# A change to a kernel

A Trainium2 kernel in raw Bass. Each change is traced through the code before it is run; then its result is given, and at the end why.

## The inputs

The reference program's inputs, by name, type and shape:

~~~text
x: float32 [3125, 256]
src: int32 [103125]
dst: int32 [103125]
edge_attr_8: float32 [103125, 8]
edge_weight: float32 [103125]
L0_gnn_Wq: float32 [256, 256]
L0_gnn_Wk: float32 [256, 256]
L0_gnn_Wv: float32 [256, 256]
L0_gnn_Wo: float32 [256, 256]
L0_ffn_router_w1: float32 [256, 128]
L0_ffn_router_b1: float32 [128]
L0_ffn_router_w2: float32 [128, 6]
L0_ffn_router_b2: float32 [6]
L0_ffn_expert_w1: float32 [6, 256, 256]
L0_ffn_expert_b1: float32 [6, 256]
L0_ffn_expert_w2: float32 [6, 256, 256]
L0_ffn_expert_b2: float32 [6, 256]
L0_ffn_expert_w3: float32 [6, 256, 256]
L0_ffn_expert_b3: float32 [6, 256]
L1_gnn_weight: float32 [256, 256]
L1_gnn_attn_l: float32 [4, 64]
L1_gnn_attn_r: float32 [4, 64]
L1_ffn_Wr: float32 [256, 8]
L1_ffn_br: float32 [8]
L1_ffn_W1: float32 [8, 256, 256]
L1_ffn_b1: float32 [8, 256]
L1_ffn_g1: float32 [8, 256]
L1_ffn_be1: float32 [8, 256]
L1_ffn_m1: float32 [8, 256]
L1_ffn_v1: float32 [8, 256]
L1_ffn_W2: float32 [8, 256, 256]
L1_ffn_b2: float32 [8, 256]
L1_ffn_g2: float32 [8, 256]
L1_ffn_be2: float32 [8, 256]
L1_ffn_m2: float32 [8, 256]
L1_ffn_v2: float32 [8, 256]
L1_ffn_Wo: float32 [8, 256, 256]
L1_ffn_bo: float32 [8, 256]
L2_gnn_W: float32 [2, 128, 256]
L2_gnn_b: float32 [2, 128]
L2_gnn_a: float32 [2, 256]
L2_ffn_weight: float32 [256, 256]
L2_ffn_bias: float32 [256]
L3_gnn_W: float32 [256, 256]
L3_gnn_b: float32 [256]
L3_ffn_gamma: float32 [256]
L3_ffn_beta: float32 [256]
L3_ffn_Wr: float32 [256, 8]
L3_ffn_br: float32 [8]
L3_ffn_W1: float32 [8, 256, 512]
L3_ffn_b1: float32 [8, 512]
L3_ffn_W2: float32 [8, 512, 256]
L3_ffn_b2: float32 [8, 256]
~~~

## The kernel

This version passes the check below. Parts that the changes do not touch are left out, as marked.

~~~python
import concourse.bass as bass
from concourse import mybir
from contextlib import ExitStack
fp32 = mybir.dt.float32
i32 = mybir.dt.int32
bf16 = mybir.dt.bfloat16
ALU = mybir.AluOpType
ACT = mybir.ActivationFunctionType
AX = mybir.AxisListType
P = 128
N = 3125
F = 256
E = 103125
TILES = -(-N // P)
# ... lines 15 to 22 left out
    def sb(self, name, shape, dt=fp32):
        return self.ctx.enter_context(self.nc.sbuf_tensor(f"{self.name}_{name}", shape, dt))
    def ps(self, name, shape, dt=fp32):
        return self.ctx.enter_context(self.nc.psum_tensor(f"{self.name}_{name}", shape, dt))
    def sem(self, name):
        self.sems.append(self.nc.alloc_semaphore(f"{self.name}_{name}"))
        return self.sems[-1]
# ... lines 30 to 37 left out
    return bass.IndirectOffsetOnAxis(ap=ap, axis=0)
# ... lines 39 to 46 left out
        ident = s.sb("ident", [P, P])
        w = s.sb("w", [P, 2, row])
        bias = s.sb("bias", [P, row]) if bias_dram is not None else None
# ... lines 50 to 59 left out
        prod = s.sb("prod", [P, F]) if dots else None
# ... lines 61 to 64 left out
            same = s.sb("same", [P, 2, 2, P])
# ... lines 66 to 82 left out
        stored = [s.sem(f"stored{v}") for v in range(2)]
# ... lines 84 to 281 left out
MIX = 4
def moe_phase(nc, name, ident_dram, left, right, x_dram, mixed_dram, out_dram, router, gate, w1, hidden_act, w2, w3, b3,
              beside, inner_norm=None):
    Ex, _, H = w1.shape
    MB = H // P
# ... lines 287 to 290 left out
    with ExitStack() as ctx:
        s = Scope(nc, ctx, name)
        ident = s.sb("ident", [P, P])
# ... lines 294 to 316 left out
        score = s.sb("score", [P, TILES, MIX])
# ... lines 318 to 331 left out
        acc = s.sb("acc", [P, GROUP, F])
        before = s.sb("before", [P, Ex, Ex])
# ... lines 334 to 340 left out
        total = s.sb("total", [P, TILES])
        if gate != "softmax":
            sel = s.sb("sel", [P, TILES, Ex])
            over = s.sb("over", [P, TILES, Ex, Ex])
            same = s.sb("same", [P, TILES, Ex, Ex])
# ... lines 346 to 369 left out
        shifted = s.sem("shifted")
# ... lines 371 to 380 left out
        stored = s.sem("stored")
# ... lines 382 to 408 left out
        with nc.Block() as block:
# ... lines 410 to 448 left out
            def _(act):
# ... lines 450 to 453 left out
                for g in range(GROUPS):
# ... lines 455 to 470 left out
                    if routed:
                        for i, (t0, t1) in enumerate(halves):
                            act.wait_ge(router_hidden, 2 * g + i + 1)
                            act.activation(rh[:, t0 * P:t1 * P], pA[:, i, 0:(t1 - t0) * P], ACT.Relu,
                                           bias=rb1[:, 0:1]).then_inc(router_act, 1)
# ... lines 476 to 710 left out
SLABS = 3
ROW = F + 4
TARGET_ROW, CHOICE, AHEAD, SHARE = F, F + 1, F + 2, F + 3
def sparse_moe_phase(nc, name, ident_dram, before_dram, x_dram, out_dram, sorted_dram, router, gate, w1, act_1, b1,
                     w2, b2, w3, b3, inner_norm=None, slab=None, clear=None):
    Ex, _, H = w1.shape
    MB = H // P
# ... lines 718 to 720 left out
    BLOCKS = TILES + Ex
# ... lines 722 to 727 left out
    with ExitStack() as ctx:
        s = Scope(nc, ctx, name)
        ident = s.sb("ident", [P, P])
# ... lines 731 to 766 left out
        prior = s.sb("prior", [P, Ex, Ex])
# ... lines 768 to 771 left out
        over_all = s.sb("over", [P, GROUP, Ex, Ex])
        same_all = s.sb("same", [P, GROUP, Ex, Ex])
# ... lines 774 to 786 left out
        ends = s.sb("ends", [P, Ex])
# ... lines 788 to 796 left out
        rows_of = s.sb("rows_of", [P, Ex], i32)
        total = s.sb("total", [P, 1], i32)
# ... lines 799 to 807 left out
        numbered_all = s.sb("numbered", [P, GROUP, Ex])
# ... lines 809 to 844 left out
        shifted = s.sem("shifted")
# ... lines 846 to 862 left out
        pool_waited = s.sem("pool_waited")
# ... lines 864 to 871 left out
        weights = [(wa[:, e], w1[e].rearrange("(k p) n -> p k n", p=P)) for e in range(Ex)]
# ... lines 873 to 885 left out
        def blocks_of(eng, run, loaded=None):
            for e in range(Ex):
# ... lines 888 to 890 left out
                first = eng.value_load(first_block[0:1, e:e + 1], min_val=0, max_val=BLOCKS - 1)
# ... lines 892 to 903 left out
        with nc.Block() as block:
            @block.sync
            def _(sp):
# ... lines 907 to 961 left out
                sp.wait_ge(weights_loaded, 16 * len(weights))
# ... lines 963 to 967 left out
            def _(pool):
# ... lines 969 to 978 left out
                pool.sem_inc(xs_turned, 1)
                pool.sem_inc(plain_ready, 1)
                pool.sem_inc(xs_read, 1)
                pool.dma_start(primed[:], ident_dram[0:1, :]).then_inc(ys_stored, 16)
                def wait_apart(sem, value):
                    pool.wait_ge(sem, value)
                    pool.sem_inc(pool_waited, 1)
# ... lines 986 to 1002 left out
                pool.sem_inc(all_added, 1)
            @block.scalar
            def _(act):
                act.wait_ge(pool_set, 1)
                act.wait_ge(const_loaded, 16 * len(consts))
                def exponentials(g):
                    for i in range(exps):
                        act.wait_ge(shifted, exps * g + i + 1)
                        act.activation(ex_all[:, 0:size(g)], z2_all[:, 0:size(g)], ACT.Exp).then_inc(exp_ready, 1)
                for step in range(PARTS + 1):
                    if step < PARTS:
                        n = size(step)
                        for i in range(norms):
                            act.wait_ge(var_ready, norms * step + i + 1)
                            act.activation(std[:, 0:n], mv[:, 0:n, 1], ACT.Sqrt, bias=epsb[:, 0:1]).then_inc(std_ready, 1)
                    if step > 0 and (not slab or step == PARTS - 2):
                        exponentials(step - 1)
                    if step < PARTS:
# ... lines 1021 to 1023 left out
                        act.activation(all_xT[:, :, 0:n * P].rearrange("p k (t n) -> p t k n", n=P),
                                       pX[:, 0:2 * n * P].rearrange("p (t k n) -> p t k n", k=2, n=P),
                                       ACT.Copy).then_inc(xT_ready, 1)
                        if routed:
                            for i, (t0, t1) in enumerate(halves(step)):
                                act.wait_ge(router_hidden, HALVES[step] + i + 1)
                                act.activation(rh[:, t0 * P:t1 * P], pA[i][:, 0:(t1 - t0) * P], ACT.Relu,
                                               bias=rb1[:, 0:1]).then_inc(router_act, 1)
# ... lines 1032 to 1034 left out
                act.wait_ge(weights_loaded, 16 * len(weights))
                act.wait_ge(plan_ready, 1)
                def run(e, b):
                    for j in range(HID):
                        act.wait_ge(hidden_product, b * HID + (j + 1))
                        if j < MB:
                            to, bias = h1[:, j, :], ha[:, e, j:j + 1]
                        else:
                            to, bias = h2[:, j - MB, :], hb[:, e, j - MB:j - MB + 1]
                        act.activation(to, pA[j][:, 0:PAIR], act_1, bias=bias).then_inc(hidden_ready, 1)
                blocks_of(act, run)
            @block.tensor
            def _(pe):
# ... lines 1048 to 1124 left out
                def turn():
# ... lines 1126 to 1153 left out
                pe.wait_ge(weights_loaded, 16 * len(weights))
# ... lines 1155 to 1159 left out
            def _(dve):
                def norm(g):
# ... lines 1162 to 1164 left out
                    for i in range(norms):
# ... lines 1166 to 1178 left out
                        if i == 1:
                            dve.drain()
                            every = [P, n, F]
                            mine = xn[:, of_part(g), 0:F]
# ... lines 1183 to 1188 left out
                def choose(g):
                    mine, n = of_part(g), size(g)
                    wide, pairs = [P, n, Ex], [P, n, Ex, Ex]
                    z, z2, ex, top, both = (v[:, 0:n] for v in (z_all, z2_all, ex_all, top_all, both_all))
                    over, same, numbered = (v[:, 0:n] for v in (over_all, same_all, numbered_all))
# ... lines 1194 to 1199 left out
                    for i in range(exps):
                        dve.tensor_reduce(top, z, AX.X, ALU.max)
                        dve.drain()
                        dve.tensor_tensor(z2, z, over_experts(top), ALU.subtract).then_inc(shifted, 1)
# ... lines 1204 to 1245 left out
                def put(g):
                    mine, n = of_part(g), size(g)
# ... lines 1248 to 1359 left out
                def weigh(e):
                    number_of = side[:, :, TARGET_ROW - F]
                    dve.tensor_scalar(outside[:], number_of, 0.0, beyond[:, 0:1], ALU.is_equal, ALU.mult)
                    dve.tensor_scalar(inside[:], number_of, -1.0, float(NP - 1), ALU.mult, ALU.add)
                    dve.tensor_scalar(is_first[:], side[:, :, CHOICE - F:CHOICE - F + 1], float(e), None, ALU.is_equal)
# ... lines 1365 to 1381 left out
                dve.tensor_scalar(aimed[:], beyond[:, 0:1].to_broadcast([P, 2]), float(NP - 1), None, ALU.add)
                dve.drain()
                dve.wait_ge(weights_loaded, 16 * len(weights))
# ... lines 1385 to 1387 left out
def ffn0(nc, a, x, out, by_expert, clear):
    p = "L0_ffn_"
    sparse_moe_phase(nc, "ffn0", a["ident"], a["before"], x, out, by_expert[0:6 * REGION, :],
                     (a[p + "router_w1"], a[p + "router_b1"], a[p + "router_w2"], a[p + "router_b2"]),
                     "softmax_top2_softmax", a[p + "expert_w1"], ACT.Relu, a[p + "expert_b1"],
                     a[p + "expert_w2"], a[p + "expert_b2"], a[p + "expert_w3"], a[p + "expert_b3"], clear=clear)
def ffn1(nc, a, left, right, x, mixed, out, beside):
    p = "L1_ffn_"
    moe_phase(nc, "ffn1", a["ident"], left, right, x, mixed, out, (a[p + "Wr"], a[p + "br"]), "softmax", a[p + "W1"],
              [(ACT.Relu, *(a[p + n + str(i)] for n in ("b", "g", "be", "m", "v"))) for i in (1, 2)],
              a[p + "W2"], a[p + "Wo"], a[p + "bo"], beside)
def ffn3(nc, a, x, slab, out, by_expert):
    p = "L3_ffn_"
    sparse_moe_phase(nc, "ffn3", a["ident"], a["before"], x, out, by_expert, (a[p + "Wr"], a[p + "br"]),
                     "top2_softmax", a[p + "W1"], ACT.Gelu, a[p + "b1"], None, None, a[p + "W2"], a[p + "b2"],
# ... lines 1403 to 1409 stand in the diff
N_EXTRA, EXTRA_BASE = 0, 1
NODE, START, DEGREE, TARGET = 0, 1, 2, 3
EDGE_ROWS = -(-E // P)
BUCKETS = P
HEADS = 8
HD = F // HEADS
MSG = HEADS * (HD + 1)
STATE = MSG + HEADS
EDGE = 1 + HEADS
BIG = 1e30
SCALE = float(HD) ** 0.5
ALL_BODIES = TILES * MAIN + 2 * SETS + SETS
def find_edges(nc, s, perm, edges_dram, edges):
    slot = s.sb("edge_slot", [P, SLOTS])
# ... lines 1424 to 1427 left out
    def gather(pool):
        pool.iota(slot[:], [[1, SLOTS]], base=0, channel_multiplier=0, allow_small_or_imprecise_dtypes=True)\
            .then_inc(slot_set, 1)
        for k in range(TILES):
            pool.indirect_dma_start(out=edges[:, k].rearrange("p s c -> p (s c)"), out_offset=None, in_=edges_dram,
                                    in_offset=rows_at(perm[:, k, START:START + 1])).then_inc(edges_loaded[k // GROUP], 16)
    def compute(dve, g):
        if g == 0:
            dve.tensor_copy(degree[:], perm[:, 0:TILES, DEGREE])
            dve.wait_ge(slot_set, 1)
            dve.drain()
        mine = slice(g * GROUP, (g + 1) * GROUP)
        dve.tensor_tensor(pen[:], slot[:].rearrange("p (a s) -> p a s", a=1).to_broadcast([P, GROUP, SLOTS]),
                          degree[:, mine].rearrange("p (t a) -> p t a", a=1).to_broadcast([P, GROUP, SLOTS]), ALU.is_ge)
        dve.drain()
# ... lines 1443 to 1448 stand in the diff
        dve.drain()
    return gather, compute
def front_phase(nc, name, a, ends_dram, keys_dram, order_dram, perm, counts, natural, place, main_bodies, edges, kv_dram,
                q_dram):
    with ExitStack() as ctx:
        s = Scope(nc, ctx, name)
        before = s.sb("before", [P, P])
        ones = s.sb("ones", [P, P])
        apart = s.sb("apart", [P, P])
        shift = s.sb("shift", [P, P])
        corner = s.sb("corner", [P, P])
        ends = s.sb("ends", [P, EDGE_ROWS], i32)
        endsf = s.sb("endsf", [P, EDGE_ROWS])
# ... lines 1462 to 1475 left out
        run = s.sb("run", [P, BUCKETS, TILES])
        keys = run[:].bitcast(i32).rearrange("p b k -> p (b k)").rearrange("p (k b) -> p k b", b=P)
        mine = s.sb("mine", [P, BUCKETS])
        total = s.sb("total", [P, BUCKETS])
# ... lines 1480 to 1489 left out
        ident = s.sb("ident", [P, P])
# ... lines 1491 to 1499 left out
        og = [s.sb(f"og{v}", [P, GROUP, 3 * MSG]) for v in range(2)]
        p_order = s.ps("p_order", [P, 512])
        p_next, p_count = p_order[:, 0:P], p_order[:, P:3 * P]
        tp = s.ps("tp", [P, 3 * 512])
# ... lines 1504 to 1528 left out
        stored = [s.sem(f"stored{v}") for v in range(2)]
# ... lines 1530 to 1532 left out
        with nc.Block() as block:
            @block.sync
            def _(sp):
                sp.dma_start(ends[:], across(ends_dram, EDGE_ROWS)).then_inc(ends_loaded, 16)
# ... lines 1537 to 1539 left out
                sp.dma_start(ident[:], a["ident"]).then_inc(const_loaded, 16)
# ... lines 1541 to 1550 left out
            def _(pool):
# ... lines 1552 to 1576 left out
                pool.partition_all_reduce(most[:], degf[:], P, bass.bass_isa.ReduceOp.max).then_inc(most_ready, 1)
# ... lines 1578 to 1580 left out
            def _(act):
                def deviate(g):
                    act.wait_ge(var_ready, g + 1)
                    act.activation(std[:], mv[:, :, 1], ACT.Sqrt, bias=epsb[:, 0:1]).then_inc(std_ready, 1)
                def copy_turned(g):
# ... lines 1586 to 1588 left out
                    act.activation(xT[g % 2][:].rearrange("p t k n -> p (t k n)"), tp[:, 0:2 * GROUP * P],
                                   ACT.Copy).then_inc(xT_ready, 1)
                def take(g, t):
                    at = g * GROUP + t
                    act.wait_ge(product_ready, at + 1)
                    if t == 0 and g >= 2:
                        act.wait_ge(stored[g % 2], 32 * (g // 2))
                    to = og[g % 2][:, t, :].rearrange("p (h d) -> p h d", d=HD + 1)
                    act.activation(to[:, :, 0:HD], po[at % 2][:, 0:3 * F].rearrange("p (h d) -> p h d", d=HD),
                                   ACT.Copy).then_inc(tile_out, 1)
# ... lines 1599 to 1602 left out
                for g in range(GROUPS):
# ... lines 1604 to 1616 left out
                    act.dma_start(rows(kv_dram, g, GROUP * P), og[g % 2][:, :, 0:2 * MSG]).then_inc(stored[g % 2], 16)
                    act.dma_start(rows(q_dram, g, GROUP * P), og[g % 2][:, :, 2 * MSG:3 * MSG]).then_inc(stored[g % 2], 16)
                for v in range(2):
                    act.wait_ge(stored[v], 32 * len(range(v, GROUPS, 2)))
            @block.tensor
            def _(pe):
                def turn(g):
# ... lines 1624 to 1667 left out
            def _(dve):
# ... lines 1669 to 1743 left out
                dve.scalar_tensor_tensor(offset[:], offset[:], -1.0, total[:], ALU.add, ALU.subtract)
# ... lines 1745 to 1747 left out
                for g in range(GROUPS):
# ... lines 1749 to 1754 left out
                    dve.tensor_reduce(rankf[:, tiles_of(g)], of.rearrange("p b k -> p k b"), AX.X, ALU.add)
# ... lines 1756 to 1770 left out
                dve.tensor_scalar(workf[:, 0:TILES], most[:], float(R - 1), float(R), ALU.add, ALU.max)
                dve.drain()
                dve.tensor_scalar(workf[:, TILES:ALL_TILES], workf[:, TILES:ALL_TILES], float(R - 1), None, ALU.add)
# ... lines 1774 to 1776 left out
                dve.tensor_scalar(bodies[:], bodies[:], R.bit_length() - 1, None, ALU.logical_shift_right)
                dve.drain()
                table = counts[:].rearrange("p (k c) -> p k c", c=2)
                dve.tensor_scalar(main_bodies[:], bodies[:, 0:TILES], float(MAIN), None, ALU.min)
                dve.tensor_scalar(table[:, :, N_EXTRA], bodies[0:1, :], float(MAIN), 0.0, ALU.subtract, ALU.max)
# ... lines 1782 to 1784 left out
                dve.tensor_tensor_scan(sumf[0:1, :], onesf[0:1, 0:ALL_TILES], workf[0:1, :], 0.0, ALU.mult, ALU.add)
                dve.drain()
                dve.tensor_tensor(sumf[0:1, :], sumf[0:1, :], workf[0:1, :], ALU.subtract)
                dve.drain()
                dve.tensor_copy(table[:, :, EXTRA_BASE], sumf[0:1, :])
                dve.drain().then_inc(done, 1)
                dve.wait_ge(done, 1)
                scale(4)
                for g in range(GROUPS):
                    mark_unused(dve, g)
def attention_phase(nc, name, a, perm, main_bodies, edges, kv_dram, q_dram, state_dram):
    with ExitStack() as ctx:
        s = Scope(nc, ctx, name)
        q = s.sb("q", [P, TILES, MSG])
# ... lines 1799 to 1808 stand in the diff
        ones = s.sb("ones", [P, TILES])
        ends = s.sb("ends", [P, TILES])
        past = all_got[:].rearrange("p s r f -> p (s r f)")[:, 0:ALL_BODIES * TILES]\
# ... lines 1812 to 1862 stand in the diff
                def wait_apart(sem, value):
# ... lines 1864 to 1925 stand in the diff
                    dve.tensor_scalar(groups[:], groups[:], SETS.bit_length() - 1, None, ALU.logical_shift_right)
                    dve.tensor_reduce(tile[:], past[:], AX.X, ALU.add)
                    dve.drain()
                    dve.tensor_tensor(past[:], past[:], over(main_bodies[:], every, "p (a t) -> p a t", a=1), ALU.mult)
                    dve.drain()
                    dve.tensor_reduce(turn[:], past[:], AX.X, ALU.add)
# ... lines 1932 to 2002 stand in the diff
        record = s.sb("record", [P, 4], i32)
        own = s.sb("own", [P, MSG])
        state = s.sb("state", [P, STATE])
        edgef = s.sb("edgef", [P, 1])
        endf = s.sb("endf", [P, 1])
        edge = s.sb("edge", [P, 1], i32)
        taken = s.sb("taken", [P, 1])
        pen = s.sb("pen", [P, 1])
        one_edge = s.sb("one_edge", [P, EDGE], i32)
        row = s.sb("row", [P, 2 * MSG])
        prod = s.sb("prod", [P, MSG])
        score = s.sb("score", [P, 2, HEADS])
        top = s.sb("top", [P, HEADS])
# ... lines 2016 to 2022 left out
        shifted = s.sem("shifted")
        weight_ready = s.sem("weight_ready")
        tile_done = s.sem("tile_done")
        stored = s.sem("stored")
        pool_waited = s.sem("pool_waited")
        def slots(eng, body):
            total = eng.value_load(counts[0:1, (ALL_TILES - 1) * 2 + EXTRA_BASE:(ALL_TILES - 1) * 2 + EXTRA_BASE + 1],
                                   min_val=0, max_val=E)
            with eng.If(total > 0):
                with eng.Fori(0, TILES) as t:
                    n = eng.value_load(counts[0:1, bass.ds(t * 2 + N_EXTRA, 1)], min_val=0, max_val=E)
                    base = eng.value_load(counts[0:1, bass.ds(t * 2 + EXTRA_BASE, 1)], min_val=0, max_val=E)
                    with eng.If(n > 0):
                        body(t, n, base)
        with nc.Block() as block:
            @block.gpsimd
            def _(pool):
                def tile(t, n, base):
                    pool.wait_ge(record_ready, t + 1)
                    pool.sem_inc(pool_waited, 1)
                    pool.indirect_dma_start(out=own[:], out_offset=None, in_=q_dram,
                                            in_offset=rows_at(record[:, NODE:NODE + 1])).then_inc(own_loaded, 16)
                    pool.dma_start(state[:], state_dram[bass.ds(t * P, P), :]).then_inc(state_loaded, 16)
                    with pool.Fori(0, n * R) as i:
                        at = base * R + i + 1
                        pool.wait_ge(edge_ready, at)
                        pool.sem_inc(pool_waited, 1)
                        pool.indirect_dma_start(out=one_edge[:], out_offset=None, in_=edges_dram,
                                                in_offset=rows_at(edge[:, 0:1])).then_inc(edge_loaded, 16)
                        pool.wait_ge(edge_loaded, at * 16)
                        pool.sem_inc(pool_waited, 1)
# ... lines 2054 to 2056 left out
                    pool.sem_inc(pool_waited, 1)
                    pool.dma_start(state_dram[bass.ds(t * P, P), :], state[:]).then_inc(stored, 16)
                    pool.wait_ge(stored, t * 16 + 16)
                slots(pool, tile)
            @block.scalar
            def _(act):
                def tile(t, n, base):
                    with act.Fori(0, n * R) as i:
                        at = base * R + i + 1
                        act.wait_ge(shifted, at)
                        act.activation(weight[:].rearrange("p a h -> p (a h)"), score[:].rearrange("p a h -> p (a h)"),
                                       ACT.Exp).then_inc(weight_ready, 1)
                slots(act, tile)
            @block.vector
            def _(dve):
                sums = state[:, 0:MSG].rearrange("p (h d) -> p h d", h=HEADS)
                peak = state[:, MSG:STATE]
                def over(ap, n):
                    return ap.rearrange("p (h a) -> p h a", a=1).to_broadcast([P, HEADS, n])
                def tile(t, n, base):
# ... lines 2077 to 2086 left out
                    with dve.Fori(0, n * R) as i:
# ... lines 2088 to 2108 left out
                        dve.drain().then_inc(shifted, 1)
# ... lines 2110 to 2144 left out
DENSE = 22
LATE = TILES - DENSE
# ... lines 2147 to 2150 left out
def find_slots(nc, s, natural, links_dram, slots, cell_at, cell_of):
# ... lines 2152 to 2157 left out
    late = slice(DENSE, TILES)
# ... lines 2159 to 2163 left out
    source = s.sb("source", [P, LATE, SLOTS])
# ... lines 2165 to 2232 left out
def add_cells(s, tables, cell_at, cell_of, rounds):
    added = [[s.sem(f"cells_added{j}_{t}") for t in range(LATE)] for j in range(2)]
    pool_waited = s.sem("cells_waited")
    def run(pool):
        issued = [0, 0]
        for i, j in rounds:
            for t in range(LATE):
                if issued[j] > 0:
                    pool.wait_ge(added[j][t], issued[j] * 16)
                    pool.sem_inc(pool_waited, 1)
# ... lines 2243 to 2246 left out
        for j in range(2):
            for t in range(LATE):
                if issued[j] > 0:
                    pool.wait_ge(added[j][t], issued[j] * 16)
                    pool.sem_inc(pool_waited, 1)
    return run
def table_phase(nc, name, a, slots, count_rows, weight_slabs, xt_dram, left, right_rows, beside):
# ... lines 2254 to 2260 left out
    with ExitStack() as ctx:
        s = Scope(nc, ctx, name)
        ident = s.sb("ident", [P, P])
# ... lines 2264 to 2302 left out
        with nc.Block() as block:
            @block.sync
            def _(sp):
                sp.dma_start(ident[:], a["ident"]).then_inc(const_loaded, 16)
# ... lines 2307 to 2320 left out
            def _(pool):
                pool.iota(iota[:], [[1, P]], base=0, channel_multiplier=0, allow_small_or_imprecise_dtypes=True)
                pool.drain().then_inc(pool_set, 1)
                pool.sem_inc(pairs_summed, AHEAD)
                pool.sem_inc(row_read, 1)
                pool.sem_inc(row_stored, 16)
                pool.sem_inc(slab_stored, 32)
# ... lines 2328 to 2335 left out
            def _(dve):
# ... lines 2337 to 2346 left out
                def pick(i):
                    dve.tensor_copy(picked[:], slots[:, :, bass.ds(i * 2, 2), :]).then_inc(slots_picked, 1)
# ... lines 2349 to 2397 left out
            def _(act):
                def read(i, v):
                    act.wait_ge(slab_stored, i * 16 + 16)
                    for c in range(CHUNKS):
# ... lines 2402 to 2405 left out
                        act.activation(weight_slab[v][:, :, at].rearrange("p n (b r) -> p n b r", b=2),
                                       of[:, BOTH:2 * BOTH], ACT.Copy).then_inc(pairs_read, 1)
# ... lines 2408 to 2413 left out
                act.sem_inc(pairs_read, 2)
                all_pairs(act, read)
def spill_phase(nc, name, perm, counts, src_dram, weight_dram, count_table, weight_table):
    with ExitStack() as ctx:
# ... lines 2418 to 2426 left out
        edge = s.sb("edge", [P, 1], i32)
        source = s.sb("source", [P, 1], i32)
# ... lines 2429 to 2438 left out
        pool_waited = s.sem("pool_waited")
        def rows_at(ap):
            return bass.IndirectOffsetOnAxis(ap=ap, axis=0)
        def slots(eng, body):
            total = eng.value_load(counts[0:1, (ALL_TILES - 1) * 2 + EXTRA_BASE:(ALL_TILES - 1) * 2 + EXTRA_BASE + 1],
                                   min_val=0, max_val=E)
# ... lines 2445 to 2451 left out
        with nc.Block() as block:
            @block.gpsimd
            def _(pool):
                def tile(t, n, base):
                    with pool.Fori(0, n * R) as i:
                        at = base * R + i + 1
                        pool.wait_ge(edge_ready, at)
                        pool.sem_inc(pool_waited, 1)
# ... lines 2460 to 2515 left out
def edge_phase(nc, name, h, number, cells_of, x_dram, out_dram):
    HEADS = 2
    HD = F // HEADS
# ... lines 2519 to 2521 left out
    BLOCKS = -(-TILES // PASSES)
    BANKS = -(-BLOCKS * HEADS // PER)
    passes = [(b, min(b + BLOCKS, TILES)) for b in range(0, TILES, BLOCKS)]
    with ExitStack() as ctx:
# ... lines 2526 to 2533 left out
        fade = s.sb("fade", [P, TILES, HEADS])
        steep = [s.sb(f"steep{v}", [P, BLOCKS * P]) for v in range(HEADS)]
        edge = [s.sb(f"edge{v}", [P, BLOCKS * P]) for v in range(HEADS)]
# ... lines 2537 to 2540 left out
        fade_ready = s.sem("fade_ready")
# ... lines 2542 to 2553 left out
        out_ready = s.sem("out_ready")
        stored = s.sem("stored")
        def rows_of(dram, b0, b1):
            return dram[b0 * P:b1 * P, :].rearrange("(k p) n -> p k n", p=P)
        with nc.Block() as block:
# ... lines 2559 to 2579 left out
            def _(act):
                act.activation(fade[:], h[:, :, F + HEADS:F + 2 * HEADS], ACT.Exp, scale=-0.2).then_inc(fade_ready, 1)
                act.wait_ge(rows_ready, 1)
                for n, (b0, b1) in enumerate(passes):
                    w = (b1 - b0) * P
                    with act.Fori(0, GROUPS) as g:
                        for k in range(GROUP):
# ... lines 2587 to 2589 left out
                            for v in range(HEADS):
                                act.wait_ge(exps_used, (g * GROUP + (n * TILES + k)) * HEADS + (v + 1))
                                act.activation(steep[v][:, 0:w], number[:, v, b0 * P:b1 * P], ACT.Exp, scale=-0.8,
                                               bias=minus[:, bass.ds(g * GROUP + k, 1), v]).then_inc(exps_ready, 1)
# ... lines 2594 to 2686 left out
def build_program(nc, a, out):
    def dram(name, shape, dt=fp32):
        return nc.dram_tensor(name, shape, dt, kind="Internal").ap()
    ident = a["ident"]
    order = dram("order", (NP, 4), i32)
    kv, q = dram("kv", (NP, 2 * MSG)), dram("q", (NP, MSG))
    state = dram("state", ((TILES + 1) * P, STATE))
# ... lines 2694 to 2700 left out
    with nc.sbuf_tensor("perm", [P, ALL_TILES, 4], i32) as perm, \
            nc.sbuf_tensor("counts", [1, ALL_TILES * 2], i32) as counts, \
            nc.sbuf_tensor("main_bodies", [P, TILES], fp32) as main_bodies, \
            nc.sbuf_tensor("place", [P, TILES], i32) as place, \
            nc.sbuf_tensor("natural", [P, TILES, 2], i32) as natural:
        with nc.sbuf_tensor("edges", [P, TILES, SLOTS, EDGE], i32) as edges:
# ... lines 2707 to 2714 left out
        with nc.sbuf_tensor("cell_at", [P, 2, LATE, SLOTS], i32) as cell_at, \
                nc.sbuf_tensor("cell_of", [P, 2, LATE, SLOTS], fp32) as cell_of:
            with nc.sbuf_tensor("zeros", [P, 640], fp32) as zeros:
                ffn0(nc, a, xs[1], xs[2], by_expert, (zeros, late_rows))
            with nc.sbuf_tensor("left", [P, TILES, F + 8], fp32) as left, \
                    nc.sbuf_tensor("right", [P, TILES, F + 8], fp32) as right:
                with nc.sbuf_tensor("slots", [P, 3, SLOT_TILES, SLOTS], fp32) as slots:
# ... lines 2722 to 2729 left out
        with nc.sbuf_tensor("h", [P, TILES, F + 4], fp32) as h, nc.sbuf_tensor("number", [P, 2, NP], fp32) as number:
# ... lines 2731 to 2733 left out
    with nc.sbuf_tensor("x6", [P, TILES, F], fp32) as x6, nc.sbuf_tensor("hw", [P, TILES, F], fp32) as hw, \
            nc.sbuf_tensor("slabs", [P, SLABS, TILES * P], fp32) as slabs:
        projection_phase(nc, "ffn2", ident, xs[5], [a["L2_ffn_weight"]], [], res_dram=xs[5],
                         bias_dram=a["L2_ffn_bias"], rows_to=x6)
        projection_phase(nc, "hw", ident, None, [a["L3_gnn_W"]], [], kept=x6, rows_to=hw,
                         ahead=[(slabs[:, j, :], weight_slabs[j, :, :]) for j in range(SLABS)])
# ... lines 2740 to 2782 left out
~~~

## The check

Each version is built for the chip and then run in the instruction-level simulator with its race detector on. The run must end, and the outputs must be finite and agree with the reference within bounds. A version can fail by a data race, a semaphore race, a deadlock, NaN or inf, wrong values, a read of memory that it has not written, or a refusal by the build. The simulator fills memory that was never written with NaN and refuses most reads of bytes that still belong to an earlier tile.

## Change 1, to the kernel above

~~~diff
--- before.py
+++ after.py
@@ -1403,7 +1403,6 @@
                      inner_norm=(a[p + "gamma"], a[p + "beta"]), slab=slab)
 R = 8
 SETS = 4
-LAG = 2
 SLOTS = 64
 MAIN = SLOTS // R
 ALL_TILES = TILES + 3
@@ -1443,6 +1442,7 @@
         dve.tensor_scalar(pen[:], pen[:], -BIG, None, ALU.mult)
         dve.drain()
         dve.wait_ge(edges_loaded[g], 16 * GROUP)
+        dve.tensor_copy(edges[:].bitcast(fp32)[:, mine, :, 0], edges[:, mine, :, 0])
         bias = edges[:].bitcast(fp32)[:, mine, :, 1:EDGE]
         dve.tensor_tensor(bias, bias, pen[:].rearrange("p t (s a) -> p t s a", a=1).to_broadcast([P, GROUP, SLOTS, HEADS]),
                           ALU.add)
@@ -1799,10 +1799,11 @@
         all_got = s.sb("got", [P, SETS, R, 2 * MSG])
         got = [all_got[:, k] for k in range(SETS)]
         index = [s.sb(f"index{k}", [P, R], i32) for k in range(SETS)]
-        prod = s.sb("prod", [P, R, HEADS, HD])
+        prod = [s.sb(f"prod{v}", [P, R, HEADS, HD + 1]) for v in range(2)]
         score = [s.sb(f"score{v}", [P, R + 1, HEADS]) for v in range(2)]
-        keep = [s.sb(f"keep{k}", [P, HEADS]) for k in range(SETS)]
-        acc = s.sb("acc", [P, TILES + 1, STATE])
+        out = [s.sb(f"out{k}", [P, STATE]) for k in range(SETS)]
+        peak = [out[k][:, MSG:STATE] for k in range(SETS)]
+        faded = [s.sb(f"faded{v}", [P, MSG]) for v in range(2)]
         ident = s.sb("ident", [P, P])
         scaled = s.sb("scaled", [P, P])
         number = s.sb("number", [P, ALL_BODIES])
@@ -1812,51 +1813,65 @@
             .rearrange("p (b t) -> p b t", t=TILES)
         tile = s.sb("tile", [P, ALL_BODIES])
         turn = s.sb("turn", [P, ALL_BODIES])
-        tile_of = s.sb("tile_of", [P, LAG + ALL_BODIES], i32)
+        first = s.sb("first", [P, ALL_BODIES])
         piece_of = s.sb("piece_of", [P, ALL_BODIES], i32)
-        done_at = s.sb("done_at", [P, TILES], i32)
+        tile_of = s.sb("tile_of", [P, ALL_BODIES], i32)
         groups = s.sb("groups", [P, 1], i32)
-        p_msg = [s.ps(f"p_msg{k}", [P, 512]) for k in range(SETS)]
-        p_q = [s.ps(f"p_q{v}", [P, 512]) for v in range(2)]
+        p_out = [s.ps(f"p_out{k}", [P, 512]) for k in range(SETS)]
+        p_stage = [s.ps(f"p_stage{v}", [P, 512]) for v in range(2)]
+        p_q = [p_stage[v][:, 0:MSG] for v in range(2)]
+        p_bias = [p_stage[v][:, MSG:MSG + R * HEADS] for v in range(2)]
+        p_index = [p_stage[v][:, MSG + R * HEADS:MSG + R * EDGE] for v in range(2)]
         p_weight = [s.ps(f"p_weight{v}", [P, 512]) for v in range(2)]
         const_loaded = s.sem("const_loaded")
         scaled_ready = s.sem("scaled_ready")
         number_set = s.sem("number_set")
         plan_ready = s.sem("plan_ready")
+        sp_waited = s.sem("sp_waited")
         q_loaded = s.sem("q_loaded")
-        index_ready = s.sem("index_ready")
+        pool_waited = s.sem("pool_waited")
+        index_ready = [s.sem(f"index_ready{k}") for k in range(SETS)]
         gathered = [s.sem(f"gathered{k}") for k in range(SETS)]
+        staged = [s.sem(f"staged{k}") for k in range(SETS)]
+        biased = [s.sem(f"biased{k}") for k in range(SETS)]
+        shifted = [s.sem(f"shifted{k}") for k in range(SETS)]
+        weights_ready = [s.sem(f"weights_ready{k}") for k in range(SETS)]
+        msg_ready = [s.sem(f"msg_ready{k}") for k in range(SETS)]
+        fade_ready = [s.sem(f"fade_ready{k}") for k in range(SETS)]
         summed = [s.sem(f"summed{k}") for k in range(SETS)]
-        pool_waited = s.sem("pool_waited")
-        staged = s.sem("staged")
-        shifted = s.sem("shifted")
-        weights_ready = s.sem("weights_ready")
-        keep_ready = s.sem("keep_ready")
-        msg_ready = s.sem("msg_ready")
-        out_ready = s.sem("out_ready")
-        stored = s.sem("stored")
-        bias = edges[:].bitcast(fp32).rearrange("p t s c -> p (t s) c")
-        source = edges[:].rearrange("p t s c -> p (t s) c")
+        out_ready = [s.sem(f"out_ready{k}") for k in range(SETS)]
+        stored = [s.sem(f"stored{k}") for k in range(SETS)]
+        edge = edges[:].bitcast(fp32).rearrange("p t s c -> p (t s) c")
         def group_count(eng):
             return eng.value_load(groups[0:1, 0:1], min_val=1, max_val=TILES * MAIN // SETS)
         def piece(eng, b):
             return eng.value_load(piece_of[0:1, bass.ds(b, 1)], min_val=0, max_val=TILES * MAIN - 1)
+        def rounds(eng):
+            return eng.Fori(1, group_count(eng) + 1)
         with nc.Block() as block:
             @block.sync
             def _(sp):
                 sp.dma_start(ident[:], a["ident"]).then_inc(const_loaded, 16)
                 sp.wait_ge(plan_ready, 1)
-                for t in range(TILES):
-                    finished = sp.value_load(done_at[0:1, t:t + 1], min_val=1, max_val=TILES * MAIN + LAG)
-                    sp.wait_ge(out_ready, finished)
-                    sp.dma_start(state_dram[t * P:(t + 1) * P, :], acc[:, t, :]).then_inc(stored, 16)
-                sp.wait_ge(stored, 16 * TILES)
+                with rounds(sp) as g:
+                    for k in range(SETS):
+                        t = sp.value_load(tile_of[0:1, bass.ds(g * SETS + (k - SETS), 1)], min_val=0, max_val=TILES)
+                        sp.wait_ge(out_ready[k], g + 1)
+                        sp.sem_inc(sp_waited, 1)
+                        sp.wait_ge(stored[k - 1], g * 16 + (16 if k == 0 else 32))
+                        sp.dma_start(state_dram[bass.ds(t * P, P), :], out[k][:]).then_inc(stored[k], 16)
+                last_round = group_count(sp)
+                for k in range(SETS):
+                    sp.wait_ge(stored[k], last_round * 16 + 32)
+                    sp.sem_inc(sp_waited, 1)
             @block.gpsimd
             def _(pool):
                 pool.iota(number[:], [[1, ALL_BODIES]], base=0, channel_multiplier=0, allow_small_or_imprecise_dtypes=True)
                 pool.drain().then_inc(number_set, 1)
                 for k in range(SETS):
+                    pool.sem_inc(stored[k], 32)
                     pool.sem_inc(summed[k], 1)
+                    pool.sem_inc(out_ready[k], 1)
                 for k in range(TILES):
                     pool.indirect_dma_start(out=q[:, k, :], out_offset=None, in_=q_dram,
                                             in_offset=rows_at(perm[:, k, NODE:NODE + 1])).then_inc(q_loaded, 16)
@@ -1864,62 +1879,80 @@
                     pool.wait_ge(sem, value)
                     pool.sem_inc(pool_waited, 1)
                 wait_apart(plan_ready, 1)
-                with pool.Fori(0, group_count(pool)) as g:
+                with rounds(pool) as g:
                     for k in range(SETS):
-                        wait_apart(index_ready, g * SETS + (k + 1))
-                        wait_apart(summed[k], g + 1)
+                        wait_apart(index_ready[k], g)
+                        wait_apart(summed[k], g)
                         for r in range(R):
                             pool.indirect_dma_start(out=got[k][:, r, :], out_offset=None, in_=kv_dram,
                                                     in_offset=rows_at(index[k][:, r:r + 1])).then_inc(gathered[k], 16)
             @block.scalar
             def _(act):
+                def find_index(k):
+                    act.activation(index[k][:], p_index[k % 2], ACT.Copy).then_inc(index_ready[k], 1)
+                def add_bias(k):
+                    act.activation(prod[k % 2][:, :, :, HD], p_bias[k % 2].rearrange("p (r h) -> p r h", h=HEADS), ACT.Copy)\
+                        .then_inc(biased[k], 1)
+                def keep_sums(k):
+                    act.activation(out[k][:, 0:MSG], p_out[k][:, 0:MSG], ACT.Copy).then_inc(out_ready[k], 1)
                 act.wait_ge(plan_ready, 1)
-                with act.Fori(0, group_count(act)) as g:
+                for k in range(SETS):
+                    act.activation(index[k][:], edge[:, bass.ds(piece(act, k) * R, R), 0], ACT.Copy).then_inc(index_ready[k], 1)
+                act.wait_ge(staged[0], 1)
+                add_bias(0)
+                with rounds(act) as g:
                     for k in range(SETS):
-                        b, v = g * SETS + k, k % 2
-                        act.wait_ge(shifted, b + 1)
-                        act.activation(p_weight[v][:, 0:R * HEADS], score[v][:, 0:R, :].rearrange("p r h -> p (r h)"),
-                                       ACT.Exp).then_inc(weights_ready, 1)
-                        act.activation(keep[k][:], score[v][:, R, :], ACT.Exp).then_inc(keep_ready, 1)
+                        b, v, after = g * SETS + (k - SETS), k % 2, (k + 1) % SETS
+                        act.wait_ge(shifted[k], g)
+                        act.activation(p_weight[v][:, 0:(R + 1) * HEADS], score[v][:].rearrange("p r h -> p (r h)"), ACT.Exp)\
+                            .then_inc(weights_ready[k], 1)
+                        act.wait_ge(stored[after], g * 16 + (16 if k < SETS - 1 else 32))
+                        act.activation(score[1 - v][:, R, :], peak[k], ACT.Identity, bias=first[:, bass.ds(b + 1, 1)])
+                        act.wait_ge(staged[after], g if k < SETS - 1 else g + 1)
+                        add_bias(after)
+                        find_index(k)
+                        act.wait_ge(summed[k], g + 1)
+                        keep_sums(k)
             @block.tensor
             def _(pe):
-                def stage(b, v):
-                    rows_of = q[:, bass.ds(piece(pe, b) // MAIN, 1), :].rearrange("p a (h d) -> p (a h) d", h=HEADS)
-                    nc.tensor.matmul(p_q[v][:, 0:F], scaled[:], rows_of[:, :, 0:HD], start=True, stop=True).then_inc(staged, 1)
+                def stage(b, k):
+                    at, ahead = piece(pe, b), piece(pe, b + SETS)
+                    nc.tensor.matmul(p_q[k % 2], scaled[:], q[:, bass.ds(at // MAIN, 1), :].rearrange("p a d -> p (a d)"),
+                                     start=True, stop=True)
+                    nc.tensor.matmul(p_bias[k % 2], ident[:], edge[:, bass.ds(at * R, R), 1:EDGE], start=True, stop=True)
+                    nc.tensor.matmul(p_index[k % 2], ident[:], edge[:, bass.ds(ahead * R, R), 0], start=True, stop=True)\
+                        .then_inc(staged[k], 1)
                 pe.wait_ge(const_loaded, 16)
                 pe.wait_ge(scaled_ready, 1)
                 pe.wait_ge(plan_ready, 1)
                 pe.wait_ge(q_loaded, 16 * TILES)
-                for v in range(2):
-                    stage(v, v)
-                with pe.Fori(0, group_count(pe)) as g:
+                for k in range(2):
+                    stage(k, k)
+                with rounds(pe) as g:
                     for k in range(SETS):
-                        b, v = g * SETS + k, k % 2
-                        pe.wait_ge(msg_ready, b + 1)
-                        stage(b + 2, v)
+                        b = g * SETS + (k - SETS)
+                        pe.wait_ge(msg_ready[k], g)
+                        pe.wait_ge(index_ready[k], g + 1)
+                        stage(b + 2, (k + 2) % SETS)
+                        pe.wait_ge(out_ready[k], g)
                         for r in range(R):
-                            last = nc.tensor.matmul(p_msg[k][:, 0:MSG], ident[:], got[k][:, r, MSG:2 * MSG],
-                                                    start=(r == 0), stop=(r == R - 1))
-                        last.then_inc(summed[k], 1)
+                            nc.tensor.matmul(p_out[k][:, 0:MSG], ident[:], got[k][:, r, MSG:2 * MSG], start=(r == 0), stop=False)
+                        pe.wait_ge(fade_ready[k], g)
+                        nc.tensor.matmul(p_out[k][:, 0:MSG], ident[:], faded[k % 2][:], start=False, stop=True).then_inc(summed[k], 1)
             @block.vector
             def _(dve):
                 def over(ap, shape, pattern, **kw):
                     return ap.rearrange(pattern, **kw).to_broadcast(shape)
-                def find_index(b, k):
-                    dve.tensor_copy(index[k][:], source[:, bass.ds(piece(dve, b) * R, R), 0]).then_inc(index_ready, 1)
                 def plan():
                     every = [P, ALL_BODIES, TILES]
                     dve.memset(ones[:], 1.0)
-                    dve.memset(tile_of[:, 0:LAG], TILES)
-                    for k in range(SETS - LAG, SETS):
-                        dve.memset(p_msg[k][:], 0.0)
-                        dve.memset(keep[k][:], 0.0)
+                    dve.memset(score[0][:, R, :], -BIG)
+                    dve.memset(out[SETS - 1][:], 0.0)
                     dve.drain()
                     dve.tensor_tensor_scan(ends[:], ones[:], main_bodies[:], 0.0, ALU.mult, ALU.add)
                     dve.drain()
                     dve.wait_ge(number_set, 1)
                     dve.tensor_scalar(groups[:], ends[:, TILES - 1:TILES], float(SETS - 1), None, ALU.add)
-                    dve.tensor_scalar(done_at[:], ends[:], float(LAG), None, ALU.add)
                     dve.tensor_tensor(past[:], over(number[:], every, "p (b a) -> p b a", a=1),
                                       over(ends[:], every, "p (a t) -> p a t", a=1), ALU.is_ge)
                     dve.drain()
@@ -1932,71 +1965,42 @@
                     dve.drain()
                     dve.tensor_tensor(turn[:], number[:], turn[:], ALU.subtract)
                     dve.drain()
+                    dve.tensor_scalar(first[:], turn[:], 0.0, -BIG, ALU.is_equal, ALU.mult)
+                    dve.tensor_copy(tile_of[:], tile[:])
                     dve.scalar_tensor_tensor(turn[:], tile[:], float(MAIN), turn[:], ALU.mult, ALU.add)
                     dve.drain()
                     dve.tensor_scalar(piece_of[:], turn[:], float(TILES * MAIN - 1), None, ALU.min)
-                    dve.tensor_copy(tile_of[:, LAG:], tile[:])
                     dve.drain().then_inc(plan_ready, 1)
-                def sums_of(t):
-                    return acc[:, bass.ds(t, 1), 0:MSG].rearrange("p a (h d) -> p (a h) d", h=HEADS)
-                def peak_of(t):
-                    return acc[:, bass.ds(t, 1), MSG:STATE].rearrange("p a h -> p (a h)")
-                def tile_at(b):
-                    return dve.value_load(tile_of[0:1, bass.ds(b, 1)], min_val=0, max_val=TILES)
-                def fade(t, k):
-                    dve.tensor_tensor(sums_of(t), sums_of(t),
-                                      over(keep[k % SETS][:], [P, HEADS, HD + 1], "p (h a) -> p h a", a=1), ALU.mult)
-                def add_sums(t, k, times):
-                    dve.wait_ge(summed[k % SETS], times)
-                    dve.tensor_tensor(sums_of(t), sums_of(t),
-                                      p_msg[k % SETS][:, 0:MSG].rearrange("p (h d) -> p h d", h=HEADS), ALU.add)\
-                        .then_inc(out_ready, 1)
                 plan()
-                for k in range(SETS):
-                    find_index(k, k)
                 dve.wait_ge(const_loaded, 16)
                 dve.tensor_scalar(scaled[:], ident[:], SCALE, None, ALU.mult).then_inc(scaled_ready, 1)
-                dve.memset(acc[:, :, 0:MSG], 0.0)
-                dve.memset(acc[:, :, MSG:STATE], -BIG)
-                dve.drain()
-                with dve.Fori(0, group_count(dve)) as g:
+                with rounds(dve) as g:
                     for k in range(SETS):
-                        b, v = g * SETS + k, k % 2
+                        v = k % 2
                         keys = got[k][:, :, 0:MSG].rearrange("p r (h d) -> p r h d", h=HEADS)[:, :, :, 0:HD]
                         values = got[k][:, :, MSG:2 * MSG].rearrange("p r (h d) -> p r h d", h=HEADS)
-                        dve.wait_ge(gathered[k], g * (16 * R) + 16 * R)
-                        dve.wait_ge(staged, b + 1)
-                        dve.tensor_tensor(prod[:], keys, over(p_q[v][:, 0:F], [P, R, HEADS, HD], "p (a h d) -> p a h d", a=1, h=HEADS),
-                                          ALU.mult)
-                        t, late = tile_at(b + LAG), tile_at(b)
-                        at = piece(dve, b)
-                        dve.tensor_copy(score[v][:, R, :], peak_of(t))
-                        find_index(b + SETS, k)
+                        mine = over(p_q[v], [P, R, HEADS, HD + 1], "p (a h d) -> p a h d", a=1, h=HEADS)
+                        weights = p_weight[v][:, 0:R * HEADS]
+                        keep = p_weight[v][:, R * HEADS:(R + 1) * HEADS]
+                        dve.wait_ge(gathered[k], g * (16 * R))
+                        dve.wait_ge(biased[k], g)
+                        dve.tensor_tensor(prod[v][:, :, :, 0:HD], keys, mine[:, :, :, 0:HD], ALU.mult)
                         dve.drain()
                         dve.tensor_reduce(score[v][:, 0:R, :].rearrange("p r h -> p (r h)"),
-                                          prod[:].rearrange("p r h d -> p (r h) d"), AX.X, ALU.add)
-                        dve.drain()
-                        dve.tensor_tensor(score[v][:, 0:R, :], score[v][:, 0:R, :], bias[:, bass.ds(at * R, R), 1:EDGE], ALU.add)
-                        dve.drain()
-                        dve.tensor_reduce(peak_of(t), score[v][:].rearrange("p r h -> p h r"), AX.X, ALU.max)
-                        dve.drain()
-                        dve.tensor_tensor(score[v][:], score[v][:], over(peak_of(t), [P, R + 1, HEADS], "p (a h) -> p a h", a=1),
-                                          ALU.subtract).then_inc(shifted, 1)
-                        fade(late, k - LAG)
-                        dve.drain()
-                        dve.wait_ge(weights_ready, b + 1)
-                        dve.tensor_tensor(values, values,
-                                          over(p_weight[v][:, 0:R * HEADS], [P, R, HEADS, HD + 1], "p (r h a) -> p r h a",
-                                               h=HEADS, a=1), ALU.mult).then_inc(msg_ready, 1)
-                        add_sums(late, k - LAG, g + (2 if k >= LAG else 1))
-                total = group_count(dve) * SETS
-                for end in range(LAG):
-                    late = tile_at(total + end)
-                    dve.drain()
-                    dve.wait_ge(keep_ready, total)
-                    fade(late, end - LAG)
-                    dve.drain()
-                    add_sums(late, end - LAG, group_count(dve) + 1)
+                                          prod[v][:].rearrange("p r h d -> p (r h) d"), AX.X, ALU.add)
+                        dve.drain()
+                        dve.tensor_reduce(peak[k], score[v][:].rearrange("p r h -> p h r"), AX.X, ALU.max)
+                        dve.drain()
+                        dve.tensor_tensor(score[v][:], score[v][:], over(peak[k], [P, R + 1, HEADS], "p (a h) -> p a h", a=1),
+                                          ALU.subtract).then_inc(shifted[k], 1)
+                        dve.wait_ge(weights_ready[k], g)
+                        dve.tensor_tensor(values, values, over(weights, [P, R, HEADS, HD + 1], "p (r h a) -> p r h a", h=HEADS, a=1),
+                                          ALU.mult).then_inc(msg_ready[k], 1)
+                        dve.wait_ge(out_ready[k - 1], g if k == 0 else g + 1)
+                        dve.tensor_tensor(faded[v][:].rearrange("p (h d) -> p h d", h=HEADS),
+                                          out[k - 1][:, 0:MSG].rearrange("p (h d) -> p h d", h=HEADS),
+                                          over(keep, [P, HEADS, HD + 1], "p (h a) -> p h a", a=1), ALU.mult)\
+                            .then_inc(fade_ready[k], 1)
 def overflow_phase(nc, name, perm, counts, edges_dram, kv_dram, q_dram, state_dram):
     with ExitStack() as ctx:
         s = Scope(nc, ctx, name)
~~~

### Trace

1. Diff in order.
   - `LAG` goes.
   - `find_edges` gains an in-place int-to-fp32 copy of edge column 0.
   - Buffers: `prod` becomes two of [P,8,8,33]; `out` (4), `faded` (2) and `first` come in; `acc`, `keep` and `done_at` leave.
   - PSUM: `p_out` 4, `p_stage` 2, `p_weight` 2. Semaphores become per set.
   - SP stores every body. Pool primes `stored`, `summed` and `out_ready`. ACT does index, bias, peak carry and evacuation. PE stages three products and adds `faded`. DVE drops sums and bias.

2. Sizes. HD=32, MSG=264, STATE=272. The stage columns end at 264+64+8=336 of 512, and 4+2+2=8 banks. SBUF: `acc` frees 26*272*4=28288 bytes. `prod` adds about 8.7 KB, `out` 4.3 KB, `faded` 2.1 KB and `first` 0.8 KB, so the total shrinks. `past` needs 5300 of 16896 elements. Semaphores: 7+44=51.

3. Column 0. The copy follows `wait_ge(edges_loaded[g], ...)` and rewrites each word where it was read. The bias add touches columns 1 to 8 only, and a drain follows. The overflow phase, printed later, reads `edges_dram`. Lines 2707 to 2714 are left out, so another reader of SBUF `edges` cannot be excluded. An index below 3200 is exact in fp32 and survives an identity product; masked biases of -1e30 times 0 give 0.

4. Bounds. g runs 1..G, G at most 50, and b=4g+k-4 runs 0..199. `stage(b + 2, ...)` reads piece b+6, at most 205 of 212. `first` at b+1 is at most 200. Tile 25 reaches row 3328=(25+1)*128, exactly the size of `state_dram`.

5. Are several `start=True` groups in one `p_stage` bank harmful? The Trainium skill's PSUM page says such a start clears bits, not data, for the whole bank. Each of these three groups is one matmul, so nothing accumulates. In `p_out[k]` the nine matmuls have one start and the bank to themselves.

6. `p_stage[v]` accesses. Round 1, k=0: ACT `add_bias(0)` after `staged[0]`>=1; DVE reads `p_q` after `biased[0]`>=1; ACT `find_index(0)` comes after `shifted[0]`>=1, later than that read. PE rewrites the bank after `msg_ready[0]`>=1 and `index_ready[0]`>=2. Meanwhile DVE and ACT use the other bank for k=1. Each pair of engines on one bank is separated by a wait.

7. `staged` counts. Sets 0 and 1 begin at 1 and reach g+1 from PE k=2 and k=3; sets 2 and 3 reach g from k=0 and k=1. ACT asks g for sets 1 to 3 and g+1 for set 0. Last trip: `staged[0]`>=G+1 is met by PE at k=2.

8. `p_weight[v]`. ACT writes 72 columns after `shifted[k]`. DVE's last reads of that bank were at k-2, with drains between them and this `shifted`. The DVE reads wait on `weights_ready[k]`. Each DVE operation has one PSUM input.

9. Peak carry. ACT writes `score[1 - v][:, R, :]` with no increment of its own; what orders DVE's max at k+1 after it? DVE waits on `biased[after]`, raised by the next ACT instruction but one of its stream, `add_bias(after)`. The skill calls the ScalarE queue strict FIFO but does not spell out completion order; the removed code had the same dependence for `keep` inside its loop, ordered there only by a later `weights_ready`, and the check accepted it. The last earlier reader of that row, ACT's own exp at k-1, is covered by ACT's wait on `shifted[k]`, which DVE raises after its wait on `weights_ready` of k-1. A small residual doubt stays.

10. `out[k]`. DVE writes the peak after `biased[k]`, which ACT raised after `stored[k]`: sets 1 to 3 ask 16g+16 = 32+16(g-1), the store of round g-1; set 0 in k=3 asks 16g+32, the store of round g. ACT overwrites the sums later still. SP reads at `out_ready[k]`>=g+1, that is 1 primed plus g copies. `faded` for k=0 reads `out[3]` at `out_ready[3]`>=g; in round 1 this is the zero memset. For k=1 it needs `out_ready[0]`>=g+1, the current round.

11. Primed counts. Could a DMA increment of `stored[k]` replace the primed 32? The first store needs `out_ready[k]`>=2, so both Pool's increment, issued after `stored[k], 32`, and ACT's are in. `summed[k]`>=2 also needs both. The SP store waits for the previous body's store, so repeated writes of one tile's rows land in order; at the last round the tail asks 16G+32, exactly the final value.

12. Gathers. Pool round g waits `index_ready[k]`>=g and `summed[k]`>=g, so `got[k]` is consumed. DVE waits g*128. ACT overwrites `index[k]` only after `shifted[k]`, which follows all those gathers. One round per set is in flight.

13. `faded[v]` is rewritten at k; the PE read at k-2 is finished since DVE waited `out_ready[k-1]`, which follows `summed[k-1]`, later in PE order. `prod[1 - v]` column HD is rewritten by ACT after `shifted[k]`, later than DVE's k-1 reduce.

14. Is there a cycle? ACT k stops at `summed[k]`. PE needs `msg_ready[k]`, `index_ready[k]`=g+1 (ACT, just before), `out_ready[k]`>=g (previous round), `fade_ready[k]`. DVE needs `weights_ready[k]` (ACT, earlier) and keep_sums of k-1 (ACT, earlier). `stored[0]` in k=3 needs SP past set 3 of round g-1 and set 0 of round g, both evacuated. Middle round 20 shifts all counts equally. No cycle forms.

15. Values. At a new tile `first` is -1e30, so the old peak drops out, keep=exp(-huge)=0 times a finite sum. Could a fully masked first piece give keep=1 and leak the previous tile? Only for degree 0. E=103125=100000+3125 suggests a self edge for each node, leaving only the 75 padding lanes, whose values stay finite; the printed lines do not prove the self edges. In later masked pieces, peak stays and keep=1 correctly. Body 0 uses `score[0]` row R = -BIG.

16. Is the HD column of `q` now read uninitialised by the full-width product? The fill of `og` is left out. The overflow phase allots its `prod` and `own` at full MSG width, and the column reaches only `p_q` columns that `mine[:, :, :, 0:HD]` skips, so no result takes it; the read itself is safe only if that fill writes the column.

17. `turn` is read for `first` and then overwritten by a later DVE operation, with no wait or drain between; that later operation itself reads `turn[:]` and rewrites it in place. The dynamic bias `first[:, bass.ds(b + 1, 1)]` has the form already used for `minus` in `edge_phase`.

18. Weighing: no certain fault. The riskiest access is the carried `score` row, closed by `biased[after]` raised behind it on ACT. Unseen readers of `edges` and degree-0 nodes are the remaining risks. The version is expected to pass.

Verdict before the run: it passes the check (chance of passing: 77 in 100).

### Result

The version passed the check.

## Why change 1 passed

A near version failed with a data race:

~~~text
RaceCondition: Single-core race (core 0)
WRITE(state) without proper synchronization with prior op WRITE(state) that updates gnn0_stored0 to 32, but this WRITE only waited on gnn0_stored0 >= 0. Both are SDMA packets (numbered per (queue, engine) ring, over the whole run, in the order their producers registered them): prior is packets on HWDGE queue of SP (qSPDynamicHW) engines 0,1,2,3,4,5,6,7,8,9,10,11,12,13,14,15 (#13 on engine 0); current is packets on HWDGE queue of SP (qSPDynamicHW) engines 0,1,2,3,4,5,6,7,8,9,10,11,12,13,14,15 (#14 on engine 0): same ring (engine 0), but no packet from #13 up to (not including) #14 carries DMB o [cut]
[cut]
~~~

From that version to this one:

~~~diff
--- before.py
+++ after.py
@@ -1828,5 +1828,5 @@
         number_set = s.sem("number_set")
         plan_ready = s.sem("plan_ready")
-        all_stored = s.sem("all_stored")
+        sp_waited = s.sem("sp_waited")
         q_loaded = s.sem("q_loaded")
         pool_waited = s.sem("pool_waited")
@@ -1858,9 +1858,11 @@
                         t = sp.value_load(tile_of[0:1, bass.ds(g * SETS + (k - SETS), 1)], min_val=0, max_val=TILES)
                         sp.wait_ge(out_ready[k], g + 1)
+                        sp.sem_inc(sp_waited, 1)
+                        sp.wait_ge(stored[k - 1], g * 16 + (16 if k == 0 else 32))
                         sp.dma_start(state_dram[bass.ds(t * P, P), :], out[k][:]).then_inc(stored[k], 16)
                 last_round = group_count(sp)
                 for k in range(SETS):
-                    sp.wait_ge(stored[k], last_round * 16 + 16)
-                    sp.sem_inc(all_stored, 1)
+                    sp.wait_ge(stored[k], last_round * 16 + 32)
+                    sp.sem_inc(sp_waited, 1)
             @block.gpsimd
             def _(pool):
@@ -1868,5 +1870,5 @@
                 pool.drain().then_inc(number_set, 1)
                 for k in range(SETS):
-                    pool.sem_inc(stored[k], 16)
+                    pool.sem_inc(stored[k], 32)
                     pool.sem_inc(summed[k], 1)
                     pool.sem_inc(out_ready[k], 1)
@@ -1905,5 +1907,5 @@
                         act.activation(p_weight[v][:, 0:(R + 1) * HEADS], score[v][:].rearrange("p r h -> p (r h)"), ACT.Exp)\
                             .then_inc(weights_ready[k], 1)
-                        act.wait_ge(stored[after], g * 16 if k < SETS - 1 else g * 16 + 16)
+                        act.wait_ge(stored[after], g * 16 + (16 if k < SETS - 1 else 32))
                         act.activation(score[1 - v][:, R, :], peak[k], ACT.Identity, bias=first[:, bass.ds(b + 1, 1)])
                         act.wait_ge(staged[after], g if k < SETS - 1 else g + 1)
~~~

Running sums are carried in `out[k]`, and each body is stored with `state_dram[bass.ds(t * P, P), :]`. Consecutive bodies of one tile therefore write the same DRAM rows, and only the last may remain. The skill page on DMA says that neither the queue nor the engine orders two DMAs; only the full completion count does.

The near version lacked that wait. Its `stored[k]` was primed with 16, so the first store of set 0 raised it to 32. That is the update to 32 in the message. The later store had "only waited on gnn0_stored0 >= 0"; it is likely the next body, k=1. The message adds that both writes used the same ring with no barrier packet between them.

Here `sp.wait_ge(stored[k - 1], g * 16 + (16 if k == 0 else 32))` stands before every store. With 32 primed, k=1 in round 1 asks 48, which is 32 plus the store of body 0. For k=0 it asks 16g+16 of set 3, which is 32+16(g-1), the store of the previous round. ACT's wait moved by the same 16, to `(16 if k < SETS - 1 else 32)`, so reuse of `out[after]` stays guarded. The tail's `last_round * 16 + 32` is exactly the final value.

On a chip. No chip run of this version is shown, and a pass in the simulator leaves that open.

The trace in hindsight. The forecast was right. Step 11 decided it: "The SP store waits for the previous body's store, so repeated writes of one tile's rows land in order". Steps 10 and 14 checked the matching ACT counts and the absence of a cycle. Step 18 ranked the carried `score` row as riskiest, while the near run broke on the stores that step 11 had closed. The pass settles, for the checker, the doubt of step 9 about that row. Steps 3 and 16 rested on left-out lines (other readers of `edges`, the fill of `og`), and step 15 guessed the self edges. The pass shows that none of these fails on the tested input; whether that input holds a real node of degree 0 is not shown.

To carry over. When a change turns one final store per tile into a store per step to the same DRAM rows, check that each store waits for the full completion count of the previous one, and recount every wait on that semaphore when its primed value moves.
